# A change to a kernel

A Trainium2 kernel in raw Bass. Each change is traced through the code before it is run; then its result is given, and at the end why.

## The inputs

From the reference program:

~~~python
kernel_name = 'mk_audio_tower_d1_tok_audfeat1024_r4_bc4ad7'
~~~

The reference program's inputs, by name, type and shape:

~~~text
x: float32 [16, 750, 256]
L0_tok_h0: float32 [8]
L0_attn_qkv_weight: float32 [768, 256]
L0_attn_proj_weight: float32 [256, 256]
L0_attn_proj_bias: float32 [256]
L0_ffn_gate_w: float32 [8, 256]
L0_ffn_expert_w: float32 [8, 256, 256]
~~~

## The kernel

This version passes the check below. Parts that the changes do not touch are left out, as marked.

~~~python
from contextlib import ExitStack
import concourse.bass as bass
from concourse import mybir
F32 = mybir.dt.float32
F32R = mybir.dt.float32r
BF16 = mybir.dt.bfloat16
I32 = mybir.dt.int32
U32 = mybir.dt.uint32
ALU = mybir.AluOpType
ACT = mybir.ActivationFunctionType
AX_X = mybir.AxisListType.X
P = 128
C = 256
KC = C // P
TAPS = 8
GRP = 32
HD = 8
E = 8
EPS = 1e-5
DEN_EPS = 1e-15
TILES = 3072 // P + E - 1
REGION = 3072 + P
BIG = 1 << 20
RSTD, SHIFT, TOKEN = C, C + 1, C + 2
ROW = C + 3
RING = 8
WLEAD = RING - 1
CONSTS = {}
# ... lines 29 to 33 left out
NCONST = _at
def audio_tower(nc, x, h0, wqkvT, wprojT, bias, gateT, wexpT, const_c, tap_c, out):
    B, N, _ = x.shape
    NL1 = (N + TAPS - 1) // 2
    NT = (NL1 + TAPS - 1) // 2
    NJ = NT // GRP
    NP = B // 2
    TT = 2 * NT // P
    Q = 2 * NJ
    LEAD = 3 * (TAPS - 2)
    SPAN = 4 * (GRP - 1) + 3 * (TAPS - 1) + 1
    EXTRA = SPAN - P
    FIRST = P - EXTRA
    MID = 2 * (GRP - 1) + TAPS
    RANK = 448
    NG = C // GRP
    HPG = P // HD
# ... lines 51 to 54 left out
    NTOK = B * NT
    assert NTOK == 3072
    sorted_rows = nc.dram_tensor("sorted_rows", (E * REGION, ROW), F32, kind="Internal").ap()
    with ExitStack() as ctx:
        def sb(name, shape, dt=F32):
            return ctx.enter_context(nc.sbuf_tensor(name, shape, dt))
        def sem(name):
            return ctx.enter_context(nc.semaphore(name))
        def two(name, shape, dt=F32):
            return [sb(f"{name}{i}", shape, dt) for i in range(2)]
# ... lines 65 to 70 left out
        def const(name):
            return consts[:, CONSTS[name][0]:CONSTS[name][1]]
        ident = const("ident")
        mask = const("mask")
# ... lines 75 to 84 left out
        before = sb("before", [P, P], BF16)
        ones = sb("ones", [P, P], BF16)
        warm_rows = sb("warm_rows", [P, 512], BF16)
# ... lines 88 to 99 left out
        rden = two("rden", [P, TT, 2 * HPG])
        den = two("den", [P, TT, 2 * HPG])
        att = two("att", [P, TT, C])
# ... lines 103 to 133 left out
        banks = [ctx.enter_context(nc.psum_tensor(f"bank{i}", [P, 2, 512], F32)) for i in range(2)]
# ... lines 135 to 137 left out
        b4, b5, b6, b7 = [ctx.enter_context(nc.psum_tensor(f"ps{i}", [P, 512], F32)) for i in range(4, 8)]
# ... lines 139 to 152 left out
        S = {n: sem(n) for n in names}
        block = ctx.enter_context(nc.Block())
        def run_steps(eng, step):
            step(-1, 1, 1, now=False, prev=False, old=False)
            step(0, 0, 1, prev=False, old=False)
            step(1, 1, 2, old=False)
            step(2, 0, 2)
            with eng.Fori(1, NP // 2 - 1) as i:
                step(i * 2 + 1, 1, i + 2)
                step(i * 2 + 2, 0, i + 2)
            step(NP - 1, 1, NP // 2 + 1, nxt=False)
            step(NP, 0, NP // 2 + 1, nxt=False, now=False)
            step(NP + 1, 1, NP // 2 + 2, nxt=False, now=False, prev=False)
        def run_tiles(eng, tile):
            for j in range(-3, RING):
                tile(j, j % RING, j // RING)
            with eng.Fori(1, (TILES - 3) // RING) as i:
                for u in range(RING):
                    tile(i * RING + u, u, i)
            for j in range((TILES - 3) // RING * RING, TILES):
                tile(j, j % RING, j // RING)
        fetched = [0]
        def fetch(eng, n, offsets, max_val):
            fetched[0] += 1
            regs = [eng.alloc_register(f"offset{fetched[0]}_{i}") for i in range(n)]
            eng.load(regs, offsets)
            return [eng.snap(r, donate=True, min_val=0, max_val=max_val) for r in regs]
        def there(k):
            return not isinstance(k, int) or 0 <= k < TILES
        @block.sync
        def _(sp):
            sp.dma_start(taps[:, :], tap_c).then_inc(S["taps_loaded"], 16)
            sp.dma_start(h0_bc[:, :], h0.rearrange("(a k) -> a k", a=1).to_broadcast([MID, TAPS])).then_inc(S["taps_loaded"], 16)
            def load(s, a):
                xs = xp[s]
                sp.dma_start(xb[a][:, 0:Q:NJ, :], xs[0:P, :, :]).then_inc(x_loaded[a], 16)
                for b in range(2):
                    sp.dma_start(xb[a][:, NJ * b + 1:NJ * (b + 1), :],
                                 xs[FIRST:N, b, :].rearrange("(j p) c -> p j c", p=P)).then_inc(x_loaded[a], 16)
# ... lines 192 to 195 left out
            sp.dma_start(consts[:, :], const_c).then_inc(S["const_loaded"], 16)
            sp.dma_start(bias_bc[:, :], bias.rearrange("(a k) -> a k", a=1).to_broadcast([P, C])).then_inc(S["const_loaded"], 16)
            sp.dma_start(wproj, wprojT.rearrange("(k p) o -> p k o", p=P)).then_inc(S["wproj_loaded"], 16)
            sp.dma_start(gate[:, :, :], gateT.rearrange("(k p) o -> p k o", p=P)).then_inc(S["wproj_loaded"], 16)
# ... lines 200 to 202 left out
            margins = sorted_rows.rearrange("(e r) c -> r e c", r=REGION)[0:P, :, :]
            sp.dma_start(margins, zero_row[:, :].rearrange("p (a c) -> p a c", a=1).to_broadcast([P, E, ROW])).then_inc(S["margin_stored"], 16)
            def step(s, a):
                sp.wait_ge(S["conv_done"], s + 2)
                load(s + 3, 1 - a)
# ... lines 208 to 218 left out
            def load_rows(k0, tiles, read_before):
                starts_at = fetch(sp, tiles, r_off[0:1, bass.ds(k0, tiles)], (E - 1) * REGION + NTOK)
                for u in range(tiles):
                    if read_before:
                        sp.wait_ge(S["y_ready"], k0 + u - (RING - 1))
                    sp.dma_start(srow[u], sorted_rows[bass.ds(starts_at[u], P), :]).then_inc(srow_loaded[u], 16)
            load_rows(0, RING, False)
            with sp.Fori(1, TILES // RING) as i:
                load_rows(i * RING, RING, True)
            load_rows(TILES // RING * RING, TILES % RING, True)
            for u in range(RING):
                sp.wait_ge(y_stored[u], 16 * ((TILES - u + RING - 1) // RING))
        @block.gpsimd
        def _(pool):
            nc.gpsimd.memset(levels[:, :], 0.0).then_inc(S["levels_zero"], 1)
            nc.gpsimd.memset(warm_rows[:, :], 0.0).then_inc(S["warm_rows_zero"], 1)
            nc.gpsimd.memset(w_off[:, :], 0)
            nc.gpsimd.memset(r_off[:, :], 0)
# ... lines 237 to 244 left out
            nc.gpsimd.tensor_copy(before[:, :], const("before"))
# ... lines 246 to 249 left out
            pool.wait_ge(S["rank_consts"], 1)
            def step(s, a, turn, now=True, prev=True, nxt=True, old=True):
                n = 1 - a
                if isinstance(s, int) and s in (0, 1):
                    pool.wait_ge(S["wexp_loaded"], 16 * (s + 1))
                    own_channel = wexp.rearrange("p (e c) -> p e c", c=C)[:, :, s * P:(s + 1) * P]
                    nc.gpsimd.tensor_tensor(own_channel, own_channel, ident.rearrange("p (a c) -> p a c", a=1).to_broadcast([P, E, P]), ALU.add).then_inc(S["wexp_plus"], 1)
                if old:
                    pool.wait_ge(S["onehot_ready"], s - 1)
                    if not (isinstance(s, int) and s < 3):
                        pool.wait_ge(S["rank_done"], s - 2)
                    nc.gpsimd.tensor_tensor(seen_part[0][:, :], seen[a][:, :], onehot[a][:, 0:E], ALU.add).then_inc(S["seen_parts"], 1)
# ... lines 262 to 265 left out
                if prev:
                    if not (isinstance(s, int) and s < 3):
                        pool.wait_ge(scattered[n], 16 * TT * (turn - 2))
                    pool.nop(nofuse=True)
                    nc.gpsimd.tensor_scalar_add(row[n][:, :, TOKEN], row[n][:, :, TOKEN], float(2 * TT * P)).then_inc(S["id_ready"], 1)
                if old:
                    pool.wait_ge(S["pos_ready"], s - 1)
                    pool.wait_ge(S["id_ready"], s - 1)
                    pool.nop(nofuse=True)
                    for t in range(TT):
                        pool.indirect_dma_start(sorted_rows, bass.IndirectOffsetOnAxis(ap=pos[a][:, t:t + 1], axis=0),
                                                row[a][:, t, :], None, bounds_check=E * REGION - 1, oob_is_err=False
                                                ).then_inc(scattered[a], 16)
                if nxt:
                    pool.wait_ge(S["h_ready"], s + 2)
                    if prev:
                        pool.wait_ge(S["h2_ready"], 2 * s)
                    for t in range(TT):
                        ins = nc.gpsimd.tensor_tensor(hb[n][:, t * C:(t + 1) * C], h[n][:, t * C:(t + 1) * C],
                                                      bias_bc[:, :], ALU.add)
                    ins.then_inc(S["hb_ready"], 1)
            run_steps(pool, step)
            def tile(j, u, turn):
                if there(j):
                    pool.wait_ge(S["y_ready"], j + 1)
                    pool.nop(nofuse=True)
                    pool.indirect_dma_start(out_rows, bass.IndirectOffsetOnAxis(ap=token[u][:, 0:1], axis=0),
                                            y[u], None, bounds_check=NTOK - 1, oob_is_err=False
                                            ).then_inc(y_stored[u], 16)
            run_tiles(pool, tile)
        @block.scalar
        def _(act):
            act.wait_ge(S["filt_ps"], 1)
            nc.scalar.activation(filt[:, :, :], b4[:, 0:3 * GRP].rearrange("p (m o) -> p m o", o=GRP), ACT.Copy).then_inc(S["filt_ready"], 1)
            for k in range(KC):
                act.wait_ge(S["wqkv_loaded"], 16 * KC)
                nc.scalar.activation(wqkv_hi[:, k, :], wqkv[k], ACT.Copy).then_inc(S["wqkv_hi_ready"], 1)
            def norm(dst, src, rstd, shift, ready):
                for t in range(TT):
                    nc.scalar.activation(dst[:, t, :], src(t), ACT.Identity, bias=shift(t), scale=rstd(t)).then_inc(S[ready], 1)
            def x2T_out(s, a):
                act.wait_ge(S["t2_done"], s - 1)
                nc.scalar.activation(x2T[a][:, :, :], tr_ps[:, :, 0:TT * P], ACT.Copy).then_inc(S["x2T_ready"], 1)
            def experts_hi(k):
                act.wait_ge(S["wexp_plus"], k + 1)
                nc.scalar.activation(wexp_hi[:, k, :], wexp, ACT.Copy).then_inc(S["wexp_hi_ready"], 1)
            def heads(ap):
                return ap.rearrange("p (g c) -> p g c", c=GRP)
            def step(s, a, turn, now=True, prev=True, nxt=True, old=True):
                n = 1 - a
                if nxt:
                    act.wait_ge(S["conv_done"], s + 2)
                    if prev:
                        act.wait_ge(S["hb_ready"], s)
                    if isinstance(s, int) and s == 0:
                        nc.scalar.activation(h[n][:, 0:2 * C], b6[:, :], ACT.Copy)
                        nc.scalar.activation(h[n][:, 2 * C:], first_tiles[2], ACT.Copy).then_inc(S["h_ready"], 1)
                    else:
                        nc.scalar.activation(h[n][:, :], conv_flat[:, 0:TT * C], ACT.Copy).then_inc(S["h_ready"], 1)
                if old and now:
                    x2T_out(s, a)
                if prev:
                    for m, bank in enumerate((b4, b5)):
                        act.wait_ge(S["at_done"], KC * (s - 1) + m + 1)
                        nc.scalar.activation(attT_hi[n][:, m, :], bank[:, 0:TT * P], ACT.Copy).then_inc(S["attT_hi_ready"], 1)
                if old and not now:
                    x2T_out(s, a)
                if nxt:
                    act.wait_ge(S["var1_ready"], s + 2)
                    nc.scalar.activation(std1[n][:, :], mv1[n][:, :, 1], ACT.Sqrt, bias=eps_t[:, 0:1]).then_inc(S["std1_ready"], 1)
# ... lines 336 to 338 left out
                if isinstance(s, int) and s == 0:
                    act.wait_ge(S["wproj_loaded"], 32)
                    nc.scalar.activation(wproj_hi[:, :, :], wproj, ACT.Copy).then_inc(S["wproj_hi_ready"], 1)
                    experts_hi(0)
                if now:
                    act.wait_ge(S["kv_ones"], 4)
                    act.wait_ge(S["kv_done"], TT * s + 1)
                    nc.scalar.activation(kv[a][:, 0, :, 0:GRP], heads(b7[:, :]), ACT.Relu).then_inc(S["kv_ready"], 1)
                    act.wait_ge(S["kv_done"], TT * s + 2)
                    nc.scalar.activation(kv[a][0:64, 1, :, 0:GRP], heads(b4[0:64, :]), ACT.Relu)
                    nc.scalar.activation(kv[a][64:P, 2, :, 0:GRP], heads(b4[64:P, :]), ACT.Relu).then_inc(S["kv_ready"], 1)
                    act.wait_ge(S["kv_done"], TT * s + 3)
                    nc.scalar.activation(kv[a][:, 3, :, 0:GRP], heads(b5[:, :]), ACT.Relu).then_inc(S["kv_ready"], 1)
                    act.wait_ge(S["q_done"], KC * s + 1)
                    nc.scalar.activation(qT[a][:, 0, :], b6[:, 0:TT * P], ACT.Relu).then_inc(S["q0_ready"], 1)
                    act.wait_ge(S["q_done"], KC * s + 2)
                    nc.scalar.activation(qT[a][:, 1, :], b7[:, 0:TT * P], ACT.Relu).then_inc(S["q1_ready"], 1)
                if isinstance(s, int) and s == 1:
                    experts_hi(1)
                if nxt:
                    act.wait_ge(S["t1_done"], s + 2)
                    nc.scalar.activation(xT_hi[n][:, :, :], tr_ps[:, :, 0:TT * P], ACT.Copy).then_inc(S["xT_hi_ready"], 1)
# ... lines 361 to 367 left out
            def tile(j, u, turn):
                if there(j + 1):
                    v = (u + 1) % 4
                    act.wait_ge(S["st_done"], j + 2)
                    nc.scalar.activation(sT_hi[v], (b4, b5)[v % 2][:, 0:C].rearrange("p (k t) -> p k t", k=KC), ACT.Copy).then_inc(S["sT_hi_ready"], 1)
                if there(j + 3):
                    r, v = (u + 3) % RING, (u + 3) % 4
                    act.wait_ge(srow_loaded[r], 16 * (turn + 1 + (u + 3) // RING))
                    nc.scalar.activation(sxn[v], srow[r][:, 0:C], ACT.Identity, bias=srow[r][:, SHIFT:SHIFT + 1],
                                         scale=srow[r][:, RSTD:RSTD + 1]).then_inc(S["sxn_ready"], 1)
            run_tiles(act, tile)
        @block.vector
        def _(dve):
# ... lines 381 to 383 left out
            for k in range(TAPS):
                nc.vector.tensor_scalar(tap_terms[:, k, :], taps[:, :], float(k), h0_bc[:, k:k + 1], ALU.is_equal, ALU.mult).then_inc(S["filt_terms"], 1)
            dve.wait_ge(S["filt_terms"], TAPS)
            dve.wait_ge(S["levels_zero"], 1)
            terms = tap_terms.rearrange("p k x -> p x k")
            nc.vector.tensor_reduce(levels[:, 0:SPAN], terms[:, 0:SPAN, :], AX_X, ALU.add)
            nc.vector.tensor_reduce(second[:, :], terms[:, SPAN:, :], AX_X, ALU.add).then_inc(S["filt_levels"], 1)
            for k in range(KC):
                dve.wait_ge(S["wqkv_hi_ready"], k + 1)
                nc.vector.tensor_tensor(wqkv_lo[:, k, :], wqkv[k], wqkv_hi[:, k, :].bitcast(F32), ALU.subtract).then_inc(S["wqkv_split"], 1)
            def stats(src, st, cnt, done):
                for t in range(TT):
                    nc.vector.bn_stats(st[:, t, :], src(t)).then_inc(S[done], 1)
            def mean_var(st, mv, cnt, done, ready):
                dve.wait_ge(S[done], TT * cnt)
                dve.nop(nofuse=True)
                for t in range(TT):
                    ins = nc.vector.bn_aggr(mv[:, t, :], st[:, t, :])
                ins.then_inc(S[ready], 1)
            def rstd_shift(mv, std, rstd, shift, cnt, std_ready, rstd_ready, shift_ready):
                dve.wait_ge(S[std_ready], cnt)
                nc.vector.reciprocal(rstd, std[:, :]).then_inc(S[rstd_ready], 1)
                dve.wait_ge(S[rstd_ready], cnt)
                nc.vector.scalar_tensor_tensor(shift, mv[:, :, 0], -1.0, rstd, ALU.mult, ALU.mult).then_inc(S[shift_ready], 1)
            def choose(s, a):
                sc3 = b6[:, 0:TT * E].rearrange("p (t e) -> p t e", e=E)
                k3 = key[a][:, :].rearrange("p (t e) -> p t e", e=E)
                o3 = onehot[a][:, :].rearrange("p (t e) -> p t e", e=E)
                def spread(v):
                    return v[:, :].rearrange("p (t o) -> p t o", o=1).to_broadcast([P, TT, E])
                dve.wait_ge(S["score_done"], s - 1)
                nc.vector.tensor_reduce(smax[a][:, :], sc3, AX_X, ALU.max).then_inc(S["smax_ready"], 1)
                dve.wait_ge(S["smax_ready"], s - 1)
                nc.vector.tensor_tensor(k3, sc3, spread(smax[a]), ALU.is_equal).then_inc(S["eq_ready"], 1)
                dve.wait_ge(S["eq_ready"], s - 1)
                nc.vector.tensor_tensor(key[a][:, :], key[a][:, :], const("tie"), ALU.mult).then_inc(S["key_ready"], 1)
                dve.wait_ge(S["key_ready"], s - 1)
                nc.vector.tensor_reduce(kmax[a][:, :], k3, AX_X, ALU.max).then_inc(S["kmax_ready"], 1)
                dve.wait_ge(S["kmax_ready"], s - 1)
                nc.vector.tensor_tensor(o3, k3, spread(kmax[a]), ALU.is_equal).then_inc(S["onehot_ready"], 1)
            def places(s, a):
                dve.wait_ge(S["rank_done"], s - 1)
                nc.vector.tensor_tensor(place[a][:, :], conv_ps[:, 1, RANK:RANK + TT * E], onehot[a][:, :], ALU.mult).then_inc(S["place_ready"], 1)
                dve.wait_ge(S["place_ready"], s - 1)
                nc.vector.tensor_reduce(pos_sum[a][:, :], place[a][:, :].rearrange("p (t e) -> p t e", e=E), AX_X, ALU.add).then_inc(S["pos_summed"], 1)
                dve.wait_ge(S["pos_summed"], s - 1)
                nc.vector.tensor_copy(pos[a][:, :], pos_sum[a][:, :]).then_inc(S["pos_ready"], 1)
            def step(s, a, turn, now=True, prev=True, nxt=True, old=True):
                n = 1 - a
                if nxt:
                    dve.wait_ge(S["h_ready"], s + 2)
                    stats(lambda t: h[n][:, t * C:(t + 1) * C], stats1[n], s + 2, "stats1_done")
                    mean_var(stats1[n], mv1[n], s + 2, "stats1_done", "var1_ready")
                if prev:
                    for m, bank in enumerate((b4, b5)):
                        dve.wait_ge(S["attT_hi_ready"], KC * (s - 1) + m + 1)
                        nc.vector.tensor_tensor(attT_lo[n][:, m, :], bank[:, 0:TT * P], attT_hi[n][:, m, :].bitcast(F32), ALU.subtract).then_inc(S["attT_lo_ready"], 1)
                if nxt:
                    rstd_shift(mv1[n], std1[n], rstd1[n][:, :], shift1[n][:, :], s + 2, "std1_ready", "rstd1_ready", "shift1_ready")
                if old and now:
                    choose(s, a)
                if isinstance(s, int) and s == 0:
                    dve.wait_ge(S["wproj_hi_ready"], 1)
                    nc.vector.tensor_tensor(wproj_lo[:, :, :], wproj, wproj_hi[:, :, :].bitcast(F32), ALU.subtract).then_inc(S["wproj_split"], 1)
                if isinstance(s, int) and s in (0, 2):
                    k = s // 2
                    dve.wait_ge(S["wexp_hi_ready"], k + 1)
                    nc.vector.tensor_tensor(wexp_lo[:, k, :], wexp, wexp_hi[:, k, :].bitcast(F32), ALU.subtract).then_inc(S["wexp_split"], 1)
                if now:
                    dve.wait_ge(S["vk_done"], s + 1)
                    vk = b6[:, 0:4 * (GRP + 1)].rearrange("p (i e) -> p i e", e=GRP + 1)
                    bd_all = bd[a][:, :, :, :].rearrange("p b m e -> p (b m) e")
                    for i in range(4):
                        nc.vector.tensor_tensor(bd_all[:, i, 0:P].rearrange("p (g e) -> p g e", e=GRP),
                                                vk[:, i:i + 1, 0:GRP].to_broadcast([P, P // GRP, GRP]),
                                                mask[:, 0:P].rearrange("p (g e) -> p g e", e=GRP), ALU.mult)
                    nc.vector.tensor_tensor(bd_all[:, :, P:], mask[:, P:].rearrange("p (a e) -> p a e", a=1).to_broadcast([P, 4, HPG]),
                                            vk[:, :, GRP:].to_broadcast([P, 4, HPG]), ALU.mult).then_inc(S["bd_ready"], 1)
                if old and now:
                    places(s, a)
                if prev:
                    dve.wait_ge(S["hb_ready"], s)
                    if not (isinstance(s, int) and s < 3):
                        dve.wait_ge(scattered[n], 16 * TT * (turn - 2))
                    dve.wait_ge(S["proj_done"], 2 * s - 1)
                    nc.vector.tensor_tensor(row[n][:, 0:2, 0:C], b4[:, :].rearrange("p (t c) -> p t c", c=C),
                                            hb[n][:, 0:2 * C].rearrange("p (t c) -> p t c", c=C), ALU.add).then_inc(S["h2_ready"], 1)
                    dve.wait_ge(S["proj_done"], 2 * s)
                    nc.vector.tensor_tensor(row[n][:, 2, 0:C], b5[:, 0:C], hb[n][:, 2 * C:3 * C], ALU.add).then_inc(S["h2_ready"], 1)
                    dve.wait_ge(S["h2_ready"], 2 * s)
                    stats(lambda t: row[n][:, t, 0:C], stats2[n], s, "stats2_done")
                if prev:
                    mean_var(stats2[n], mv2[n], s, "stats2_done", "var2_ready")
                if nxt:
                    dve.wait_ge(S["xT_hi_ready"], s + 2)
                    nc.vector.tensor_tensor(xT_lo[n][:, :, :], tr_ps[:, :, 0:TT * P], xT_hi[n][:, :, :].bitcast(F32), ALU.subtract).then_inc(S["xT_lo_ready"], 1)
                if prev:
                    rstd_shift(mv2[n], std2[n], row[n][:, :, RSTD], row[n][:, :, SHIFT], s, "std2_ready", "rstd2_ready", "shift2_ready")
                if old and not now:
                    choose(s, a)
                    places(s, a)
                if now:
                    nds = [bank[:, 0:KC * (P + HPG)].rearrange("p (m e) -> p m e", e=P + HPG) for bank in (b7, b4, b5)]
                    for t, nd in enumerate(nds):
                        dve.wait_ge(S["vkq_done"], TT * s + t + 1)
                        nc.vector.tensor_scalar_add(den[a][:, t, :].rearrange("p (m e) -> p m e", e=HPG), nd[:, :, P:], DEN_EPS).then_inc(S["den_copied"], 1)
                    for t in range(TT):
                        dve.wait_ge(S["den_copied"], TT * s + t + 1)
                        nc.vector.reciprocal(rden[a][:, t, :], den[a][:, t, :]).then_inc(S["rden_ready"], 1)
                    for t, nd in enumerate(nds):
                        dve.wait_ge(S["rden_ready"], TT * s + t + 1)
                        for m in range(KC):
                            ins = nc.vector.tensor_tensor(
                                att[a][:, t, m * P:(m + 1) * P].rearrange("p (g e) -> p g e", e=HD),
                                nd[:, m, 0:P].rearrange("p (g e) -> p g e", e=HD),
                                rden[a][:, t, m * HPG:(m + 1) * HPG].rearrange("p (g o) -> p g o", o=1).to_broadcast([P, HPG, HD]),
                                ALU.mult)
                        ins.then_inc(S["att_ready"], 1)
            run_steps(dve, step)
            steps = [0]
            def link(ins):
                steps[0] += 1
                ins.then_inc(S["plan_step"], 1)
                dve.wait_ge(S["plan_step"], steps[0])
            def over(v, n, m):
                return v.rearrange("p (a m) -> p a m", a=1).to_broadcast([P, n, m])
            def each(v, n, m):
                return v.rearrange("p (n a) -> p n a", a=1).to_broadcast([P, n, m])
            F = NTOK // P
            total = b7[:, 0:E]
            dve.wait_ge(S["total_done"], 1)
            nc.vector.tensor_scalar_add(last_row[:, :], total, -float(P))
            link(nc.vector.tensor_tensor(count[:, :], total, const("base"), ALU.subtract))
            link(nc.vector.tensor_tensor(more[:, :, :], each(count[:, :], E, F), over(const("full"), E, F), ALU.is_gt))
            link(nc.vector.tensor_reduce(full_tiles[:, :], more[:, :, :], AX_X, ALU.add))
            link(nc.vector.tensor_tensor(upto[:, :, :], over(full_tiles[:, :], E, E), const("upto").rearrange("p (e f) -> p e f", f=E), ALU.mult))
            link(nc.vector.tensor_reduce(ends[:, :], upto[:, :, :], AX_X, ALU.add))
            link(nc.vector.tensor_tensor(starts[:, :], ends[:, :], full_tiles[:, :], ALU.subtract))
            nc.vector.scalar_tensor_tensor(first_row[:, :], starts[:, :], -float(P), const("base"), ALU.mult, ALU.add)
            link(nc.vector.tensor_tensor(past[:, :, 1:], over(ends[:, :], TILES, E), each(const("tile"), TILES, E), ALU.is_le))
            link(nc.vector.tensor_tensor(own[:, :, :], past[:, :, 0:E], past[:, :, 1:], ALU.subtract))
            nc.vector.tensor_tensor(own_first[:, :, :], own[:, :, :], over(first_row[:, :], TILES, E), ALU.mult)
            link(nc.vector.tensor_tensor(own_last[:, :, :], own[:, :, :], over(last_row[:, :], TILES, E), ALU.mult))
            nc.vector.tensor_reduce(row_at[:, :], own_first[:, :, :], AX_X, ALU.add)
            link(nc.vector.tensor_reduce(row_end[:, :], own_last[:, :, :], AX_X, ALU.add))
# ... lines 529 to 532 left out
            link(nc.vector.tensor_tensor(twice[:, :], row_at[:, :], row_from[:, :], ALU.subtract))
            nc.vector.tensor_scalar(w_off[:, WLEAD:WLEAD + TILES], expert[:, :], float(E - 1), float(C), ALU.min, ALU.mult)
            nc.vector.tensor_scalar(skip[:, :], twice[:, :], const("lane"), float(BIG), ALU.is_gt, ALU.mult).then_inc(S["plan_ready"], 1)
            dve.wait_ge(S["plan_ready"], 1)
            def tile(j, u, turn):
                if there(j + 1):
                    v = (u + 1) % 4
                    dve.wait_ge(S["sT_hi_ready"], j + 2)
                    nc.vector.tensor_tensor(sT_lo[v], (b4, b5)[v % 2][:, 0:C].rearrange("p (k t) -> p k t", k=KC),
                                            sT_hi[v].bitcast(F32), ALU.subtract).then_inc(S["sT_lo_ready"], 1)
                if there(j):
                    if not (isinstance(j, int) and j < RING):
                        dve.wait_ge(y_stored[u], 16 * turn)
                    nc.vector.tensor_tensor(token[u][:, :], srow[u][:, TOKEN:TOKEN + 1], skip[:, bass.ds(j, 1)], ALU.add)
                    dve.wait_ge(S["expert_done"], j + 1)
                    nc.vector.tensor_tensor(y[u], (b6, b7)[u % 2][:, 0:C], srow[u][:, 0:C], ALU.add).then_inc(S["y_ready"], 1)
            run_tiles(dve, tile)
        @block.tensor
        def _(pe):
            pe.wait_ge(S["warm_rows_zero"], 1)
            pe.wait_ge(S["filt_levels"], 1)
            nc.tensor.matmul(b4[:, 0:GRP], levels[:, LEAD:LEAD + P], second[:, :], start=True, stop=True)
            nc.tensor.matmul(b4[:, GRP:2 * GRP], levels[:, 0:P], second[:, :], start=True, stop=True)
            nc.tensor.matmul(b4[:, 2 * GRP:3 * GRP], levels[:, P:2 * P], second[:, :], start=True, stop=True).then_inc(S["filt_ps"], 1)
            pe.wait_ge(S["filt_ready"], 1)
            def conv(a, x_count, tiles):
                pe.wait_ge(x_loaded[a], x_count)
                def rows(q, further):
                    t, g = divmod(q, 4)
                    inner = 0 < q % NJ < NJ - 1
                    return nc.tensor.matmul(tiles[t][GRP * g:GRP * (g + 1), :],
                                            filt[:, 2 if further else 0 if q % NJ == 0 else 1, :],
                                            xb[a][:, q + 1 if further else q, :], start=not further,
                                            stop=further or not inner, tile_position=(0, GRP * g))
                for q, further in [(0, 0), (1, 0), (2, 0), (3, 0), (4, 0), (1, 1), (2, 1), (3, 1), (4, 1), (5, 0),
                                   (6, 0), (7, 0), (8, 0), (9, 0), (10, 0), (11, 0), (8, 1), (9, 1), (10, 1), (7, 1)]:
                    ins = rows(q, bool(further))
                ins.then_inc(S["conv_done"], 1)
            def flip(dst, src, s_ready, base):
                for t in range(TT):
                    pe.wait_ge(S[s_ready], base + t + 1)
                    for m in range(KC):
                        ins = nc.tensor.transpose(dst(m)[:, t * P:(t + 1) * P], src[:, t, m * P:(m + 1) * P], ident)
                return ins
            def split_product(o, lhsT, rhs):
                terms = [(l, r, k) for k in range(KC) for l, r in ((0, 0), (0, 1), (1, 0))]
                for i, (l, r, k) in enumerate(terms):
                    ins = nc.tensor.matmul(o, lhsT[l](k), rhs[r](k), start=i == 0, stop=i == len(terms) - 1)
                return ins
            def warm_up(n):
                for _ in range(n):
                    nc.tensor.matmul(b5[:, :], warm_rows[:, 0:P], warm_rows[:, :], start=True, stop=True)
            def second_norm_flip(s, a):
                flip(lambda m: tr_ps[:, m, :], xn2[a], "xn2_ready", TT * (s - 2)).then_inc(S["t2_done"], 1)
            def scores(s, a):
                pe.wait_ge(S["x2T_ready"], s - 1)
                for t in range(TT):
                    for k in range(KC):
                        ins = nc.tensor.matmul(b6[:, t * E:(t + 1) * E], x2T[a][:, k, t * P:(t + 1) * P], gate[:, k, :],
                                               start=k == 0, stop=k == KC - 1)
                ins.then_inc(S["score_done"], 1)
            def keys_values(s, a, t, bank):
                split_product(bank[:, :], [lambda k, x=x: x[:, k, t * P:(t + 1) * P] for x in (xT_hi[a], xT_lo[a])],
                              [lambda k, w=w: w[:, k, C:] for w in (wqkv_hi, wqkv_lo)]).then_inc(S["kv_done"], 1)
            def ranks(s, a):
                pe.wait_ge(S["onehot_ready"], s - 1)
                if not (isinstance(s, int) and s < 3):
                    pe.wait_ge(S["seen_ready"], s - 2)
                o = conv_ps[:, 1, RANK:RANK + TT * E]
                nc.tensor.matmul(o, before[:, :], onehot[a][:, :], start=True, stop=False)
                nc.tensor.matmul(o.rearrange("p (t e) -> p t e", e=E), ones[:, :],
                                 seen[a][:, :].rearrange("p (t e) -> p t e", t=1).to_broadcast([P, TT, E]), start=False, stop=False)
                nc.tensor.matmul(o[:, E:].rearrange("p (t e) -> p t e", e=E), ones[:, :],
                                 onehot[a][:, 0:E].rearrange("p (t e) -> p t e", t=1).to_broadcast([P, TT - 1, E]), start=False, stop=False)
                nc.tensor.matmul(o[:, 2 * E:], ones[:, :], onehot[a][:, E:2 * E], start=False, stop=True).then_inc(S["rank_done"], 1)
            def step(s, a, turn, now=True, prev=True, nxt=True, old=True):
                n = 1 - a
                if isinstance(s, int) and s == -1:
                    conv(0, 48, conv_tiles)
                    conv(1, 48, first_tiles)
                    pe.wait_ge(S["const_loaded"], 32)
                    pe.wait_ge(S["rank_consts"], 1)
                    warm_up(3)
                elif isinstance(s, int) and s == 0:
                    pe.wait_ge(S["h_ready"], 2)
                elif nxt:
                    pe.wait_ge(S["h_ready"], s + 1)
                    if not (isinstance(s, int) and s < 3):
                        pe.wait_ge(S["place_ready"], s - 2)
                    conv(n, 48 * turn, conv_tiles)
                if old and now:
                    pe.wait_ge(S["xT_lo_ready"], s + 1)
                    second_norm_flip(s, a)
                if now:
                    if isinstance(s, int) and s == 0:
                        pe.wait_ge(S["wqkv_split"], KC)
                    pe.wait_ge(S["xT_lo_ready"], s + 1)
                    if prev:
                        pe.wait_ge(S["att_ready"], TT * (s - 1) + 1)
                    keys_values(s, a, 0, b7)
                if prev:
                    pe.wait_ge(S["att_ready"], TT * s)
                    for m, bank in enumerate((b4, b5)):
                        for t in range(TT):
                            ins = nc.tensor.transpose(bank[:, t * P:(t + 1) * P], att[n][:, t, m * P:(m + 1) * P], ident)
                        ins.then_inc(S["at_done"], 1)
                if old and not now:
                    second_norm_flip(s, a)
                if now:
                    if old:
                        scores(s, a)
                    for t, bank in enumerate((b4, b5)):
                        if prev:
                            pe.wait_ge(S["attT_lo_ready"], KC * (s - 1) + t + 1)
                        keys_values(s, a, t + 1, bank)
                    for m, bank in enumerate((b6, b7)):
                        if m == 0 and old:
                            pe.wait_ge(S["eq_ready"], s - 1)
                        if m == 1:
                            pe.wait_ge(S["kv_ready"], TT * s + 1)
                        split_product(bank[:, 0:TT * P], [lambda k, w=w: w[:, k, m * P:(m + 1) * P] for w in (wqkv_hi, wqkv_lo)],
                                      [lambda k, x=x: x[:, k, :] for x in (xT_hi[a], xT_lo[a])]).then_inc(S["q_done"], 1)
                    pe.wait_ge(S["kv_ready"], TT * s + TT)
                    pe.wait_ge(S["q0_ready"], s + 1)
                    for b in range(2):
                        for m in range(KC):
                            i = KC * b + m
                            for k, seg in enumerate(((0, 1), (3, 2))[b]):
                                for g in range(4):
                                    ins = nc.tensor.matmul(b6[GRP * g:GRP * (g + 1), i * (GRP + 1):(i + 1) * (GRP + 1)],
                                                           kv[a][:, seg, 4 * m + g, 0:GRP], kv[a][:, seg, NG + 4 * m + g, :],
                                                           start=k == 0, stop=k == 1, tile_position=(0, GRP * g))
                    ins.then_inc(S["vk_done"], 1)
                elif old and not prev:
                    scores(s, a)
                if old and now:
                    if nxt:
                        pe.wait_ge(S["h_ready"], s + 2)
                    ranks(s, a)
                if prev:
# ... lines 673 to 675 left out
                    for t in range(TT):
                        o = b4[:, t * C:(t + 1) * C] if t < 2 else b5[:, 0:C]
                        ins = split_product(o, [lambda k, x=x: x[:, k, t * P:(t + 1) * P] for x in (attT_hi[n], attT_lo[n])],
                                            [lambda k, w=w: w[:, k, :] for w in (wproj_hi, wproj_lo)])
                        if t > 0:
                            ins.then_inc(S["proj_done"], 1)
                if old and not now:
                    if prev:
                        scores(s, a)
                    ranks(s, a)
                    if prev:
                        warm_up(8)
                if nxt:
                    flip(lambda m: tr_ps[:, m, :], xn1[n], "xn1_ready", TT * (s + 1)).then_inc(S["t1_done"], 1)
                if isinstance(s, int) and s == -1:
                    warm_up(8)
                if now:
                    pe.wait_ge(S["bd_ready"], s + 1)
                    pe.wait_ge(S["q1_ready"], s + 1)
                    for t, bank in enumerate((b7, b4, b5)):
                        if prev and t > 0:
                            pe.wait_ge(S["h2_ready"], 2 * (s - 1) + t)
                        for m in range(KC):
                            o = bank[:, m * (P + HPG):(m + 1) * (P + HPG)]
                            if t == 1:
                                for b in range(2):
                                    ins = nc.tensor.matmul(o[64 * b:64 * b + 64, :], qT[a][:, m, P + 64 * b:P + 64 * b + 64],
                                                           bd[a][:, b, m, :], start=True, stop=True, tile_position=(0, 64 * b))
                            else:
                                ins = nc.tensor.matmul(o, qT[a][:, m, t * P:(t + 1) * P], bd[a][:, t // 2, m, :],
                                                       start=True, stop=True)
                        ins.then_inc(S["vkq_done"], 1)
            run_steps(pe, step)
            last = (NP - 1) % 2
            nc.tensor.matmul(b7[:, 0:E], ones[:, :], seen[last][:, :], start=True, stop=False)
            for t in range(TT):
                ins = nc.tensor.matmul(b7[:, 0:E], ones[:, :], onehot[last][:, t * E:(t + 1) * E], start=False, stop=t == TT - 1)
            ins.then_inc(S["total_done"], 1)
            pe.wait_ge(S["plan_ready"], 1)
            pe.wait_ge(S["wexp_split"], KC)
            warm_up(7)
            offsets = [None] * (RING - 1) + fetch(pe, 1, w_off[0:1, WLEAD:WLEAD + 1], (E - 1) * C)
            def tile(j, u, turn):
                if there(j + 2):
                    v = (u + 2) % 4
                    pe.wait_ge(S["sxn_ready"], j + 3)
                    if not (isinstance(j, int) and j < 0):
                        pe.wait_ge(S["sT_lo_ready"], j + 1)
                    for m in range(KC):
                        ins = nc.tensor.transpose((b4, b5)[v % 2][:, m * P:(m + 1) * P], sxn[v][:, m * P:(m + 1) * P], ident)
                    ins.then_inc(S["st_done"], 1)
                if there(j + 1):
                    if u == 0:
                        offsets[:] = fetch(pe, RING, w_off[0:1, bass.ds(WLEAD + 1 + j, RING)], (E - 1) * C)
                    v = (u + 1) % 4
                    off = offsets[u]
                    if not (isinstance(j, int) and j < 1):
                        pe.wait_ge(S["y_ready"], j)
                    pe.wait_ge(S["sT_lo_ready"], j + 2)
                    split_product((b6, b7)[v % 2][:, 0:C], [lambda k, x=x: x[:, k, :] for x in (sT_hi[v], sT_lo[v])],
                                  [lambda k, x=x: x[:, k, bass.ds(off, C)] for x in (wexp_hi, wexp_lo)]).then_inc(S["expert_done"], 1)
            run_tiles(pe, tile)
_INS = ['x', 'L0_tok_h0', 'L0_attn_qkv_weight', 'L0_attn_proj_weight', 'L0_attn_proj_bias', 'L0_ffn_gate_w', 'L0_ffn_expert_w']
_OUTS = [((16, 192, 256), 'float32')]
def kernel(**inputs):
# ... lines 741 to 758 left out
    columns = {
        "ident": lane == _np.arange(P),
        "mask": _np.concatenate([lane // HD == _np.arange(P) // HD, lane // HD == _np.arange(P // HD)], axis=1),
        "tie": _np.tile(_np.arange(E, 0, -1), 3),
        "ids": lane + P * _np.arange(6) - 6 * P,
# ... lines 764 to 779 left out
    for name, a in put.items():
        a = _np.ascontiguousarray(a)
        arrays[f"in_{name}_dram"] = a
        args.append(nc.dram_tensor(f"in_{name}_dram", a.shape, _mybir.dt.from_np(a.dtype), kind="ExternalInput").ap())
    for i, (shape, dtype) in enumerate(_OUTS):
        dt = _mybir.dt.from_np(_np.dtype(dtype))
        args.append(nc.dram_tensor(f"out_{i}_dram", shape, dt, kind="ExternalOutput").ap())
# ... lines 787 to 790 left out
~~~

## The check

Each version is built for the chip and then run in the instruction-level simulator with its race detector on. The run must end, and the outputs must be finite and agree with the reference within bounds. A version can fail by a data race, a semaphore race, a deadlock, NaN or inf, wrong values, a read of memory that it has not written, or a refusal by the build. The simulator fills memory that was never written with NaN and refuses most reads of bytes that still belong to an earlier tile.

## Change 1, to the kernel above

~~~diff
--- before.py
+++ after.py
@@ -405,6 +405,22 @@
                 nc.vector.reciprocal(rstd, std[:, :]).then_inc(S[rstd_ready], 1)
                 dve.wait_ge(S[rstd_ready], cnt)
                 nc.vector.scalar_tensor_tensor(shift, mv[:, :, 0], -1.0, rstd, ALU.mult, ALU.mult).then_inc(S[shift_ready], 1)
+            def divide(s, a):
+                nds = [bank[:, 0:KC * (P + HPG)].rearrange("p (m e) -> p m e", e=P + HPG) for bank in (b7, b4, b5)]
+                for t, nd in enumerate(nds):
+                    dve.wait_ge(S["vkq_done"], TT * s + t + 1)
+                    nc.vector.tensor_scalar_add(den[a][:, t, :].rearrange("p (m e) -> p m e", e=HPG), nd[:, :, P:], DEN_EPS).then_inc(S["den_copied"], 1)
+                for t in range(TT):
+                    dve.wait_ge(S["den_copied"], TT * s + t + 1)
+                    nc.vector.reciprocal(rden[a][:, t, :], den[a][:, t, :]).then_inc(S["rden_ready"], 1)
+                for t, nd in enumerate(nds):
+                    dve.wait_ge(S["rden_ready"], TT * s + t + 1)
+                    ins = nc.vector.tensor_tensor(
+                        att[a][:, t, :].rearrange("p (m g e) -> p m g e", m=KC, e=HD),
+                        nd[:, :, 0:P].rearrange("p m (g e) -> p m g e", e=HD),
+                        rden[a][:, t, :].rearrange("p (m g o) -> p m g o", m=KC, o=1).to_broadcast([P, KC, HPG, HD]),
+                        ALU.mult)
+                    ins.then_inc(S["att_ready"], 1)
             def choose(s, a):
                 sc3 = b6[:, 0:TT * E].rearrange("p (t e) -> p t e", e=E)
                 k3 = key[a][:, :].rearrange("p (t e) -> p t e", e=E)
@@ -453,10 +469,9 @@
                     dve.wait_ge(S["vk_done"], s + 1)
                     vk = b6[:, 0:4 * (GRP + 1)].rearrange("p (i e) -> p i e", e=GRP + 1)
                     bd_all = bd[a][:, :, :, :].rearrange("p b m e -> p (b m) e")
-                    for i in range(4):
-                        nc.vector.tensor_tensor(bd_all[:, i, 0:P].rearrange("p (g e) -> p g e", e=GRP),
-                                                vk[:, i:i + 1, 0:GRP].to_broadcast([P, P // GRP, GRP]),
-                                                mask[:, 0:P].rearrange("p (g e) -> p g e", e=GRP), ALU.mult)
+                    nc.vector.tensor_tensor(bd_all[:, :, 0:P].rearrange("p i (g e) -> p i g e", e=GRP),
+                                            vk[:, :, 0:GRP].rearrange("p i (a e) -> p i a e", a=1).to_broadcast([P, 4, P // GRP, GRP]),
+                                            mask[:, 0:P].rearrange("p (a g e) -> p a g e", a=1, e=GRP).to_broadcast([P, 4, P // GRP, GRP]), ALU.mult)
                     nc.vector.tensor_tensor(bd_all[:, :, P:], mask[:, P:].rearrange("p (a e) -> p a e", a=1).to_broadcast([P, 4, HPG]),
                                             vk[:, :, GRP:].to_broadcast([P, 4, HPG]), ALU.mult).then_inc(S["bd_ready"], 1)
                 if old and now:
@@ -472,6 +487,8 @@
                     nc.vector.tensor_tensor(row[n][:, 2, 0:C], b5[:, 0:C], hb[n][:, 2 * C:3 * C], ALU.add).then_inc(S["h2_ready"], 1)
                     dve.wait_ge(S["h2_ready"], 2 * s)
                     stats(lambda t: row[n][:, t, 0:C], stats2[n], s, "stats2_done")
+                if now and not nxt:
+                    divide(s, a)
                 if prev:
                     mean_var(stats2[n], mv2[n], s, "stats2_done", "var2_ready")
                 if nxt:
@@ -482,23 +499,8 @@
                 if old and not now:
                     choose(s, a)
                     places(s, a)
-                if now:
-                    nds = [bank[:, 0:KC * (P + HPG)].rearrange("p (m e) -> p m e", e=P + HPG) for bank in (b7, b4, b5)]
-                    for t, nd in enumerate(nds):
-                        dve.wait_ge(S["vkq_done"], TT * s + t + 1)
-                        nc.vector.tensor_scalar_add(den[a][:, t, :].rearrange("p (m e) -> p m e", e=HPG), nd[:, :, P:], DEN_EPS).then_inc(S["den_copied"], 1)
-                    for t in range(TT):
-                        dve.wait_ge(S["den_copied"], TT * s + t + 1)
-                        nc.vector.reciprocal(rden[a][:, t, :], den[a][:, t, :]).then_inc(S["rden_ready"], 1)
-                    for t, nd in enumerate(nds):
-                        dve.wait_ge(S["rden_ready"], TT * s + t + 1)
-                        for m in range(KC):
-                            ins = nc.vector.tensor_tensor(
-                                att[a][:, t, m * P:(m + 1) * P].rearrange("p (g e) -> p g e", e=HD),
-                                nd[:, m, 0:P].rearrange("p (g e) -> p g e", e=HD),
-                                rden[a][:, t, m * HPG:(m + 1) * HPG].rearrange("p (g o) -> p g o", o=1).to_broadcast([P, HPG, HD]),
-                                ALU.mult)
-                        ins.then_inc(S["att_ready"], 1)
+                if now and nxt:
+                    divide(s, a)
             run_steps(dve, step)
             steps = [0]
             def link(ins):
@@ -579,9 +581,9 @@
                 for i, (l, r, k) in enumerate(terms):
                     ins = nc.tensor.matmul(o, lhsT[l](k), rhs[r](k), start=i == 0, stop=i == len(terms) - 1)
                 return ins
-            def warm_up(n):
+            def warm_up(n, bank=b5):
                 for _ in range(n):
-                    nc.tensor.matmul(b5[:, :], warm_rows[:, 0:P], warm_rows[:, :], start=True, stop=True)
+                    nc.tensor.matmul(bank[:, :], warm_rows[:, 0:P], warm_rows[:, :], start=True, stop=True)
             def second_norm_flip(s, a):
                 flip(lambda m: tr_ps[:, m, :], xn2[a], "xn2_ready", TT * (s - 2)).then_inc(S["t2_done"], 1)
             def scores(s, a):
@@ -631,6 +633,8 @@
                         pe.wait_ge(S["att_ready"], TT * (s - 1) + 1)
                     keys_values(s, a, 0, b7)
                 if prev:
+                    if not now:
+                        warm_up(9, b6)
                     pe.wait_ge(S["att_ready"], TT * s)
                     for m, bank in enumerate((b4, b5)):
                         for t in range(TT):
~~~

### Trace

1. Hunks in order.
 - New helper `divide(s, a)`: holds the old closing block. It touches `den`, `rden`, `att`, PSUM b7/b4/b5, and `vkq_done`, `den_copied`, `rden_ready`, `att_ready`. The two per-`m` multiplies become one with shape [128, 2, 16, 8].
 - `bd` build: four multiplies become one with shape [128, 4, 4, 32], from b6 and `mask` into `bd[a]`.
 - `if now and not nxt: divide(s, a)` is placed after `stats` on `row[n]`.
 - The old closing block becomes `if now and nxt: divide(s, a)`.
 - `warm_up` gains `bank=b5`.
 - PE gains `if not now: warm_up(9, b6)` at the head of the `prev` part.

2. Constants. x gives B=16 and N=192. NL1=99, NT=53 if N is 192, but the output is (16, 192, 256) and the code asserts `B * NT == 3072`, so NT=192 and N follows from that: NL1=391 or 390, thus N near 774. NP=8, TT=2*192/128=3, KC=2, HPG=16. The step calls are -1, 0, 1, 2, then `Fori(1, 3)` for 3..6, then 7 (`nxt=False`), 8 (`nxt=False, now=False`) and 9 (`prev=False` too).

3. Does the new `bd` multiply cover the same elements? The output `bd_all[:, :, 0:P]` split into (g e) has steps 144, 32, 1 and counts 4, 4, 32. The input `vk[:, :, 0:GRP]` with a=1 broadcast has steps 33, 0, 1. `mask[:, 0:P]` has steps 0, 32, 1. Element (i, g, e) is vk[i, e]·mask[32g+e], which is what the old `for i in range(4)` wrote. The shapes of all three are [128, 4, 4, 32].

4. Does the new `att` multiply cover the same elements? Output column is m·128+g·8+e. `nd[:, :, 0:P]` gives m·144+g·8+e in the bank, at most 287, inside 512. `rden[a][:, t, :]` is 32 wide and splits as m=2, g=16, o=1, so it reads m·16+g with step 0 along e. The old slices `m * HPG:(m + 1) * HPG` are the same values.

5. Are three free dimensions legal for a Vector tensor_tensor? The Trainium skill (page on DVE scalar operands) names a layout `s3s3d3_tt` with three 3-D patterns. If partition were one of the three, these operands would be refused. Its SBUF page settles what is counted: an operand is a start address with step/count pairs, and the partition count is the separate `num_active_channels`. Three free dimensions therefore fit. Each multiply has one PSUM input (`vk` or `nd`) and one SBUF input, under the limit of one PSUM tensor, and PSUM is fp32. Outputs are SBUF. Partition dim 0 is unaltered.

6. Do the semaphore counts hold? Old `att_ready` fired once per t on the m=1 multiply; new fires once per t on the only multiply. `den_copied` and `rden_ready` remain three per step. PE's `att_ready` waits of `TT * (s - 1) + 1` and `TT * s` are satisfied as before. `bd_ready` still rides on the second (`P:`) multiply. The large multiply in front carries no increment. The Vector page says the queue is strict FIFO and that the next op does not start until the pipe empties, so the increment of the later multiply follows the earlier one's writes. The two write disjoint columns.

7. Which steps take the early `divide`? `now and not nxt` is true only for s=7, a=1. Steps -1, 8 and 9 have `now=False`; 0..6 have `nxt` and keep the old place. Each `now` step runs exactly one `divide`. For s=3..6 the flags are Python defaults, so the symbolic s does no harm.

8. Can step 7 deadlock, as `divide` now stands before `mean_var(stats2...)`? It waits `vkq_done` ≥ 22, 23, 24. PE's needs for those are `bd_ready` 8 (issued earlier on DVE), `q1_ready` 8, and `h2_ready` 13 and 14. DVE increments `h2_ready` to 14 before `divide` and itself waits for 2·7=14. With `nxt=False` PE has no `flip` of xn1 between projection and vkq. Ranks and scores precede the projection and feed on `choose(7)`, also earlier on DVE.

9. Could ACT hold back `q1_ready` for `var2_ready`, which now comes after `divide`? Lines 336 to 338 and 361 to 367 are left out. The q1 activation is printed directly after q0, ahead of 361. For 336 to 338: a wait there on this step's `var2_ready` would need `stats2`, hence `proj_done`, hence PE past `pe.wait_ge(S["kv_ready"], TT * s + TT)`, whose increments ACT issues after line 338. That cycle would already hang the version before. So q1 does not depend on the moved `mean_var`. Lines 673 to 675 precede the projection, and DVE has seen `proj_done` 14 before reaching `divide`, so they have been passed.

10. Does the early `divide` disturb memory? `mean_var` and `rstd_shift` use `stats2`, `mv2`, `std2` and `row[0]`; `divide` uses `den[1]`, `rden[1]`, `att[1]`. They are disjoint. `mean_var` keeps its own `stats2_done` wait. `att[1]` was last read by the transposes of step 6, for batch 5. Those precede `at_done`, which ACT awaits before `attT_hi_ready`; DVE's `attT_lo` wait of step 6 followed that. The overwrite at step 7 is ordered. The b4/b5 data read are vkq results signalled per t.

11. What does later work miss from the delay? `second_norm_flip(7)` waits `xn2_ready` to TT·6, from step 6. `second_norm_flip(8)` is in step 8 and only starts later; DVE reaches `mean_var` after `divide` without needing step 8 of PE. No cycle.

12. `warm_up(9, b6)` runs where `prev and not now`: s=8 only, since s=9 has `prev=False` and s=-1 too. Who may still read b6? In step 7, `choose(7)` reads scores: PE waited `eq_ready` 6 before the q matmul. ACT's q0 read: PE waited `q0_ready` 8. DVE's `vk` reads: PE waited `bd_ready` 8 before the vkq matmuls, and step 6 orders the larger multiply before that increment. All b6 readers are closed before the nine matmuls.

13. Does the junk in b6 reach a result? After it in step 8, `scores(8)` writes b6 columns 0..23 with `start=k == 0`, overwriting, on the same engine, where the PSUM page says matmul writes land in issue order. `choose(8)` waits `score_done` 7 before reading. The expert tiles also begin with `start=True`. `warm_rows` was zeroed and awaited by `pe.wait_ge(S["warm_rows_zero"], 1)`. The output [128, 512] fp32 fills one bank. The default `b5` is bound before `warm_up` is defined, and other calls are unaltered.

14. Weighing: no fault is found. The riskiest accesses are the nine writes to b6 in step 8, closed by `pe.wait_ge(S["bd_ready"], s + 1)` in step 7, and the early `divide`, closed by the `h2_ready` increments ahead of it. A small doubt remains over builder treatment of the three-free-dimension patterns. The forecast is a pass.

Verdict before the run: it passes the check (chance of passing: 90 in 100).

### Result

The version passed the check.

## Why change 1 passed

A near version failed with a data race:

~~~text
PsumBankConflict: PSUM bank conflict (core 0): DVE READ(ps5) and the earlier PE WRITE(ps5) both use PSUM bank 5, partitions 0-31, and nothing orders them: the earlier instruction is PE instruction #1054 and engine DVE is only synchronized with PE instructions through #1046.
Prior Instruction I-2806 :  PE Matmult out=[dt.float32@ps5_set:[[512, 128], [1, 512]]] in=[dt.bfloat16@warm_rows_set:[[512, 128], [1, 512]], dt.bfloat16@warm_rows_set:[[512, 128], [1, 128]]] start_tensor_calc=True stop_tensor_calc=True tile_size=(128, 128) tile_position=(0, 0) 
[cut]
~~~

From that version to this one:

~~~diff
--- before.py
+++ after.py
@@ -582,7 +582,7 @@
                     ins = nc.tensor.matmul(o, lhsT[l](k), rhs[r](k), start=i == 0, stop=i == len(terms) - 1)
                 return ins
-            def warm_up(n):
+            def warm_up(n, bank=b5):
                 for _ in range(n):
-                    nc.tensor.matmul(b5[:, :], warm_rows[:, 0:P], warm_rows[:, :], start=True, stop=True)
+                    nc.tensor.matmul(bank[:, :], warm_rows[:, 0:P], warm_rows[:, :], start=True, stop=True)
             def second_norm_flip(s, a):
                 flip(lambda m: tr_ps[:, m, :], xn2[a], "xn2_ready", TT * (s - 2)).then_inc(S["t2_done"], 1)
@@ -635,5 +635,5 @@
                 if prev:
                     if not now:
-                        warm_up(8)
+                        warm_up(9, b6)
                     pe.wait_ge(S["att_ready"], TT * s)
                     for m, bank in enumerate((b4, b5)):
~~~

The weakest place is step 8 on PE, where the warm-up matmuls run before `pe.wait_ge(S["att_ready"], TT * s)`. With `nxt` and `now` false, no wait in that step precedes them. DVE may then still be in `divide(7)`, whose t=2 add and multiply read b5, the tensor `ps5`. DVE's only tie to PE there is `vkq_done` 24, which covers PE's vkq matmuls but none issued later.

`warm_up(9, b6)` keeps this right. Every earlier b6 reader has already been awaited: `choose(7)`'s score reads through `eq_ready` 6, ACT's q copy through `q0_ready` 8, DVE's `vk` reads through `bd_ready` 8.

The near version ran `warm_up(8)` into b5. Its message reports a DVE read of `ps5` against a PE write from `warm_rows`, with DVE synchronized through #1046 and the write at #1054. The gap of eight equals the eight warm-ups, so the reader is likely a t=2 `divide` read; the message as printed does not name the DVE instruction. The original kernel has no warm-up there: `att_ready` stood before PE's next b5 write.

The rule is on the PSUM page and in the message: two engines on one bank and quadrant must be ordered.

On a chip. No chip run of this version is shown, and a pass in the simulator leaves that open.

The trace in hindsight. The forecast was right. Step 12 decided it by listing b6's readers and the waits that cover them; it did not note that b5 at the same spot would race.

Step 2 is false in "x gives B=16 and N=192" and in "NL1=391 or 390, thus N near 774". NT=192 gives NL1 377 or 378, and `FIRST`=110 with five further 128-row blocks gives N=750, NL1=378. Step 4's "at most 287" is only a loose bound for the numerator: the top index is 144+127=271, and 287 is the last column of the whole `nd` view.

Step 6's "so the increment of the later multiply follows the earlier one's writes" rests on the strict FIFO order, not on the pipe emptying: the Vector page calls the DRAIN no data-visibility fence. The strict FIFO statement that step 6 takes from the Vector page stands on the PSUM page.

Step 8's "feed on `choose(7)`" holds for ranks only: `choose(7)` waits for `score_done` 6, so the scores come before it.

Steps 9 and 11 touch left-out ACT lines; step 9 argues around them. The pass settles the builder's acceptance of three free dimensions.

To carry over. When filler matmuls are moved ahead of a wait, list the last readers of the bank they overwrite on every other engine and check that PE has already waited for each.
